# A change to a kernel

A Trainium2 kernel in raw Bass. Each change is traced through the code before it is run; then its result is given, and at the end why.

## The inputs

The reference program's inputs, by name, type and shape:

~~~text
x: float32 [8, 128, 256]
ctx_2048: float32 [8, 128, 256]
L0_attn_Wq: float32 [1024, 256]
L0_attn_Wk: float32 [2048, 256]
L0_attn_Wv: float32 [2048, 256]
L0_attn_Wb: float32 [16, 256]
L0_attn_Wa: float32 [8, 256]
L0_attn_Wg: float32 [1024, 256]
L0_attn_Wo: float32 [256, 1024]
L0_attn_A_log: float32 [8]
L0_attn_dt_bias: float32 [8]
L0_attn_conv_q: float32 [1024, 4]
L0_attn_conv_k: float32 [2048, 4]
L0_attn_conv_v: float32 [2048, 4]
L0_attn_o_norm_w: float32 [128]
L0_xattn_time_decay: float32 [256]
L0_xattn_time_first: float32 [256]
L0_ffn_gate_w: float32 [12, 256]
L0_ffn_w1: float32 [12, 32, 256]
L0_ffn_w2: float32 [12, 256, 32]
L0_ffn_w3: float32 [12, 32, 256]
~~~

## The kernel

This version passes the check below. Parts that the changes do not touch are left out, as marked.

~~~python
from contextlib import ExitStack
import numpy as np
import concourse.bass as bass
from concourse import mybir
ALU = mybir.AluOpType
ACT = mybir.ActivationFunctionType
AX = mybir.AxisListType.X
F32 = mybir.dt.float32
BF16 = mybir.dt.bfloat16
P = 128
B, L, C = 8, 128, 256
H, D, NH, TAPS = 8, 128, 2, 4
KC = C // P
CH = 2 * B
BLK = 32
SUB = 16
NB = P // SUB
E_, F_ = 12, 32
HID = E_ * F_
HT = HID // P
CAP = -(-(B * L * 5) // (E_ * 4))
BIG = 1e30
KQ = 3 * P
UNITS = [(t, half) for half in range(2) for t in (1, 2, 0)] + [(t, half) for t in (3, 4) for half in range(2)]
NU = len(UNITS)
RING = 4
FEW = 3
class Signal:
    def __init__(self, sem, names, step=1, credit=0):
        self.sem, self.names, self.step, self.credit = sem, names, step, credit
        self.per = len(names) * step
        self.seen = 0
    def at(self, name, rnd=0):
        return (rnd + self.credit) * self.per + (self.names.index(name) + 1) * self.step
    def next(self, name):
        assert self.names[self.seen % len(self.names)] == name, (name, self.names[self.seen % len(self.names)])
        self.seen += 1
        return self.sem
PREP = ([("dt0", "S"), ("dt1", "S"), ("dt2", "S"), ("cs", "S"), ("nrm", "V")]
        + [(n, "V") for i in range(4) for n in (f"e1_{2 * i}", f"e1_{2 * i + 1}", f"e2_{i}")] + [(f"vt{i}", "V") for i in range(4)])
SOLVE = ([("ga0", "S"), ("ga1", "S"), ("ta", "S"), ("tb", "V"), ("lt", "S"), ("ly", "V"), ("mt0", "S"), ("mt1", "S"), ("my0", "V"), ("my1", "V")]
         + [("w1_0", "S"), ("w1_1", "S"), ("r2_0", "V"), ("r2_1", "V"), ("w2_0", "S"), ("w2_1", "S")]
         + [("o0", "V"), ("o1", "V"), ("ot0", "S"), ("ot1", "S")] + [(f"wo{i}", "V") for i in range(4)])
SCALAR_ORDER = ("+0 +1 -0 ga0 +2 -1 ga1 +3 -2 q0 dt0 +4 -3 dt1 dt2 +5 -4 +6 -5 q1 +7 -6 cs +8 -7 +9 -8 -9 ta nr yd lt "
                "mt0 mt1 w1_0 w1_1 w2_0 w2_1 sq0 sq1 rt ot0 ot1").split()
VECTOR_ORDER = ("u u u u u u u u u u u u u u u s u s s u s s u s s u s s u s s u s s u s s u s s u s s u s s u s s u "
                "s s u s s s s s u xa u tb xc rb e1_0 e1_1 ly e2_0 e1_2 e1_3 e2_1 my0 e1_4 my1 e1_5 rq e2_2 e1_6 r2_0 "
                "e1_7 r2_1 e2_3 vt0 vt1 vt2 on0 ms0 vt3 on1 ms1 rf wo0 wo1 wo2 wo3").split()
TENSOR_ORDER = ("0 1 2 ga0 dt0 3 ga1 dt1 4 5 dt2 6 ca 7 cs 8 nrm 9 ta tb e1_0 lt e1_1 ly e2_0 e1_2 mt0 e1_3 mt1 e2_1 "
                "my0 e1_4 my1 e1_5 w1_0 e2_2 w1_1 e1_6 r2_0 e1_7 r2_1 e2_3 w2_0 vt0 w2_1 vt1 o0 vt2 o1 vt3 ot0 ot1 "
                "wo0 wo1 wo2 wo3").split()
E_STEPS = " ".join(f"e1_{2 * i} e1_{2 * i + 1} e2_{i}" for i in range(4))
FIRST_SCALAR_ORDER = "+0 +1 +2 -0 +3 -1 +4 -2 q0 +5 -3 -4 -5 q1 +6 dt0 dt1 dt2 cs +7 nr -6 +8 -7 +9 -8 -9".split()
FIRST_VECTOR_ORDER = ("u " * 24 + "rb rq " + "u " * 6 + E_STEPS + " vt0 vt1 vt2 vt3").split()
FIRST_TENSOR_ORDER = ("0 1 2 3 4 5 dt0 dt1 dt2 6 ca cs 7 nrm 8 9 " + E_STEPS + " vt0 vt1 vt2 vt3").split()
class Ring:
    def __init__(self, banks, tiles, filled, emptied):
        self.banks, self.names, self.by, self.filled_sem = banks, [n for n, _ in tiles], dict(tiles), filled
        self.fills = Signal(filled, self.names)
        self.empties = {e: Signal(emptied[e], [n for n in self.names if self.by[n] == e], credit=1) for e in "VS"}
    def tile(self, name):
        return self.banks[self.names.index(name) % FEW]
    def emptied(self, name):
        return self.empties[self.by[name]]
    def before(self, name):
        i = self.names.index(name)
        if i >= FEW:
            return self.names[i - FEW], 0
        return self.names[max(j for j in range(len(self.names)) if j % FEW == i)], 1
def rep(ap, axis, n):
    shape = list(ap.shape)
    assert shape[axis] == 1
    shape[axis] = n
    return ap.broadcast_to(shape)
def build(nc, x, ctxt, w_qkv, w_gate, conv_w, w_ba, w_o, a_log, dt_bias, o_norm, t_decay, t_first,
          gate_w, w13, w2, consts, masks, y_init, expand, out):
    with ExitStack() as ctx:
        scope = [ctx]
        def sb(name, shape, dt=F32):
            return scope[0].enter_context(nc.sbuf_tensor(name, shape, dt))
        def sem(name):
            return ctx.enter_context(nc.semaphore(name))
# ... lines 83 to 130 left out
        nr = sb("nr", [P, 24])
        rb = sb("rb", [P, CH])
# ... lines 133 to 159 left out
        T_ = [P, KC, B, L]
# ... lines 161 to 180 left out
        G = sb("G", [P, HT, B * L])
        blocks = nc.dram_tensor("blocks", (NB * CH, SUB, SUB), F32, kind="Internal").ap()
        solved = nc.dram_tensor("solved", (NB * CH, SUB, SUB), F32, kind="Internal").ap()
        bank = [ctx.enter_context(nc.psum_tensor(f"bank{i}", [P, 512], F32)) for i in range(8)]
        def dg(par, ch):
            return AM1s[par][:, ch, 0:P] if ch < B else AM2s[par][:, ch - B, 64:192]
        s_x = [Signal(sem(f"x_loaded_{i}"), ["x"], 16) for i in range(2)]
        s_first = Signal(sem("first_inputs_loaded"), ["constants", "w_ba"], 16)
        s_ld = Signal(sem("loaded"), ["inputs"], 16)
        N_LD = 9
# ... lines 191 to 198 left out
        post = Ring(bank[3:6], SOLVE, sem("solve_tile_filled"), {"V": sem("vector_emptied_solve_tile"), "S": sem("scalar_emptied_solve_tile")})
# ... lines 200 to 219 left out
        PRE_D = (["var"] + ["xn" + str(b) for b in range(B)] + [f"xt{i}" for i in range(4)] + ["bparity", "gz", "gl"])
# ... lines 221 to 224 left out
        UH = [(t, f) for f in range(2) for t in range(HT)]
        NUH = len(UH)
        POST_P = ([f"k{i}" for i in range(4)] + [f"v{i}" for i in range(4)] + ["z0", "z1"]
# ... lines 228 to 230 left out
        POST_A = (["sdev2", "k1", "k3", "v0", "v1", "v2", "v3"] + [f"{n}{cc}" for cc in range(KC) for n in ("e1b", "e2b", "e1", "e2")]
# ... lines 232 to 234 left out
        POST_D = (["var2"] + [f"n{b}" for b in range(B)] + ["k0", "k2"]
# ... lines 236 to 245 left out
        def _(sp):
# ... lines 247 to 255 left out
            def load_projection(h):
                src = w_qkv[bass.ds(h, 1)] if not isinstance(h, int) else w_qkv[h:h + 1]
                sp.dma_start(wq[:, :, :, :], src.rearrange("o p k t n -> (o p) k t n")).then_inc(s_w.next("w"), 16)
            def load_convolution(h):
                src = conv_w[bass.ds(h, 1)] if not isinstance(h, int) else conv_w[h:h + 1]
                sp.dma_start(cw[:, :, :], src.rearrange("o p t n -> (o p) t n")).then_inc(s_cw.next("cw"), 16)
            def load_gate(h):
                src = w_gate[bass.ds(h, 1)] if not isinstance(h, int) else w_gate[h:h + 1]
                sp.dma_start(wg[:, :, :], src.rearrange("o p k n -> (o p) k n")).then_inc(s_wg.next("wg"), 16)
            def load_out(h):
                src = w_o[bass.ds(h, 1)] if not isinstance(h, int) else w_o[h:h + 1]
                sp.dma_start(wo[:, :], src.rearrange("o p n -> (o p) n")).then_inc(s_wo.next("wo"), 16)
            def gather(h, par):
                AM = AMs[par][:, :, :].rearrange("p b (c n) -> p b c n", n=P)
                for c, name in enumerate(("e1_7", "e2_3")):
                    sp.wait_ge(prep.emptied(name).sem, prep.emptied(name).at(name, h))
                    for q in range(NB):
                        r = slice(SUB * q, SUB * q + SUB)
                        dst = blocks[CH * q + B * c:CH * q + B * c + B].rearrange("b k i -> k b i")
                        sp.dma_start(dst, AM[r, :, 4 * c, r]).then_inc(s_sc.next(f"{c}{q}"), 16)
                sp.wait_ge(s_sc.sem, s_sc.at(f"1{NB - 1}", h))
                sp.dma_start(Bl[:, :, :], blocks[:, :, :]).then_inc(s_bl.next("b"), 16)
            def start_solve():
                sp.dma_start(Yl[:, :, :], y_init).then_inc(s_yi.next("yi"), 16)
            def scatter(h, loads, more):
                sp.wait_ge(s_so.sem, s_so.at(f"{SUB - 2}s", h))
                sp.dma_start(solved[:, :, :], Yl[:, :, :]).then_inc(s_sd.next("y"), 16)
                sp.wait_ge(s_z.sem, s_z.at("z", h - 1))
                sp.wait_ge(s_sd.sem, s_sd.at("y", h))
                for q in range(NB):
                    dst = Yc[SUB * q:SUB * q + SUB, :, SUB * (q % 2):SUB * (q % 2) + SUB]
                    sp.dma_start(dst, solved[CH * q:CH * q + CH].rearrange("c r i -> r c i")).then_inc(s_yc.next(str(q)), 16)
                if more:
                    start_solve()
                if loads:
                    sp.wait_ge(s_pro.sem, s_pro.at(f"u{NU - 1}", h + 1))
                    load_projection(h + 2)
                    sp.wait_ge(s_cv.sem, s_cv.at(f"u{NU - 1}_3", h + 1))
                    load_convolution(h + 2)
            def phase(h, par, loads):
                gather(h, par)
                if not (isinstance(h, int) and h == 0):
                    sp.wait_ge(post.fills.sem, post.fills.at("ga1", h - 1))
                load_gate(h)
                if not (isinstance(h, int) and h == 0):
                    sp.wait_ge(post.fills.sem, post.fills.at("wo3", h - 1))
                load_out(h)
                scatter(h, loads, not (isinstance(h, int) and h == H - 1))
            load_projection(0)
            load_convolution(0)
            for dst, src in loads:
                sp.dma_start(dst, src).then_inc(s_ld.sem, 16)
            start_solve()
            sp.wait_ge(s_cv.sem, s_cv.at(f"u{NU - 1}_3", 0))
            load_projection(1)
            load_convolution(1)
# ... lines 312 to 317 left out
            phase(H - 1, 1, False)
            sp.wait_ge(post.fills.sem, post.fills.at("wo3", H - 1))
            sp.dma_start(ctk[:, :, :], ctxt.rearrange("b l c -> l b c")).then_inc(s_ctx.next("ctx"), 16)
            sp.dma_start(sW13[:, :, :, :], w13).then_inc(s_ctx.next("w13"), 16)
# ... lines 322 to 327 left out
        def _(pool):
# ... lines 329 to 340 left out
            def decay_rows(h):
                hs = bass.ds(h, 1) if not isinstance(h, int) else slice(h, h + 1)
                g.tensor_tensor(Gb[:, :, :], rep(lower.rearrange("p (o l) -> p o l", o=1), 1, B), rep(gl[:, :, hs], 2, L), ALU.mult).then_inc(s_gb.next("gb"), 1)
            decay_rows(0)
            with pool.Fori(0, H - 1) as h:
                pool.wait_ge(prep.fills.sem, prep.fills.at("dt2", h))
                decay_rows(h + 1)
                pool.wait_ge(post.fills.sem, post.fills.at("ly", h))
                pool.wait_ge(s_yd.sem, s_yd.at("yd", h))
                g.tensor_tensor(Yc[:, :, SUB:BLK], T16[:, :, SUB:BLK], T16[:, :, SUB:BLK], ALU.add).then_inc(s_z.next("z"), 1)
            pool.wait_ge(post.fills.sem, post.fills.at("wo3", H - 1))
            g.memset(Pp[:, :, :, 0:1], -1e38)
            g.memset(Aa[:, :, :, 0:1], 0.0)
# ... lines 354 to 370 left out
        def _(act):
# ... lines 372 to 379 left out
            def gates():
                act.wait_ge(s_ld.sem, 16 * N_LD)
                act.wait_ge(s_preP.sem, s_preP.at("ba"))
                a(bsig[:, :, :, :], bank[3][:, 0:256].rearrange("p (c n h) -> p c n h", n=2, h=H), ACT.Sigmoid).then_inc(s_preA.next("sig"), 1)
                act.wait_ge(s_preD.sem, s_preD.at("gz"))
                a(sm[1][:, :, :], sm[1][:, :, :], ACT.Exp, scale=-1.0).then_inc(s_preA.next("gexp"), 1)
                a(al[:, :], al[:, :], ACT.Exp)
                a(wdec[:, :], td[:, :], ACT.Exp).then_inc(s_preA.next("aexp"), 1)
            def tap(u, h):
                t, _ = UNITS[u]
                act.wait_ge(s_pro.sem, s_pro.at(f"u{u}", h))
                if u >= RING:
                    act.wait_ge(s_si.sem, s_si.at(f"u{u - RING}", h))
                else:
                    last = max(w for w in range(NU) if w % RING == u)
                    act.wait_ge(s_si.sem, s_si.at(f"u{last}", h - 1))
                a(acc[:, u % RING, :, :], bank[6 + u % 2][:, :].rearrange("p (b l) -> p b l", b=4), ACT.Copy,
                  scale=cw[:, t, 3:4]).then_inc(s_tap.next(f"u{u}"), 1)
# ... lines 398 to 410 left out
            def squares(i, h):
                bs = slice(4 * i, 4 * i + 4)
                act.wait_ge(s_si.sem, s_si.at(f"u{3 * i + 2}", h))
                a(sq[:, bs, :], kq[:, bs, :], ACT.Square).then_inc(s_sq.next(str(i)), 1)
            def decay(name, h):
                act.wait_ge(prep.fills.sem, prep.fills.at(name, h))
                if name == "cs":
                    a(colsum[:, :], prep.tile("cs")[:, 0:P], ACT.Copy).then_inc(prep.emptied("cs").next("cs"), 1)
                    return
                if name == "dt2":
                    ps = prep.tile("dt2")[:, :].rearrange("p (b l) -> p b l", b=B)
                    a(DT2[:, :, 0:64], ps, ACT.Exp)
                    a(DT2[:, :, 64:192].rearrange("p b (l n) -> p b l n", n=NH),
                      rep(ps.rearrange("p b (l o) -> p b l o", o=1), 3, NH), ACT.Exp).then_inc(prep.emptied("dt2").next("dt2"), 1)
                    return
                i = int(name[2])
                bs = slice(4 * i, 4 * i + 4)
                ps = prep.tile(name)[:, :].rearrange("p (b l) -> p b l", b=4)
# ... lines 429 to 432 left out
            def take(name, h, dst, func, rows=slice(0, P), split=4):
                act.wait_ge(post.fills.sem, post.fills.at(name, h))
                return a(dst, post.tile(name)[rows, :].rearrange("p (b d) -> p b d", b=split), func)
            def solve_step(name, h):
                k = int(name[-1]) if name[-1].isdigit() else 0
                bs = slice(4 * k, 4 * k + 4)
                if name[:2] == "ga":
                    take(name, h, gate[:, bs, :], ACT.Silu).then_inc(post.emptied(name).next(name), 1)
                elif name == "ta":
                    act.wait_ge(post.fills.sem, post.fills.at(name, h))
                    a(T16[:, :, 0:SUB], post.tile(name)[:, 0:CH * SUB].rearrange("p (c n) -> p c n", c=CH), ACT.Copy).then_inc(post.emptied(name).next(name), 1)
                elif name == "lt":
                    act.wait_ge(s_yd.sem, s_yd.at("yd", h))
                    take(name, h, T32[32:64, :, :], ACT.Copy, slice(32, 64), CH)
                    take(name, h, T32[96:128, :, :], ACT.Copy, slice(96, 128), CH).then_inc(post.emptied(name).next(name), 1)
                elif name == "yd":
                    act.wait_ge(s_xc.sem, s_xc.at("xc", h))
                    for q in range(4):
                        r = slice(BLK * q, BLK * q + BLK)
                        ins = a(Yd[r, :, BLK * q:BLK * q + BLK], Yc[r, :, :], ACT.Copy)
                        if q < 2:
                            a(Xd[r, :, BLK * q:BLK * q + BLK], Xc[r, :, :], ACT.Copy)
                    ins.then_inc(s_yd.next("yd"), 1)
                elif name[:2] == "mt":
                    take(name, h, T64[64:128, 8 * k:8 * k + 8, :], ACT.Copy, slice(64, 128), 8).then_inc(post.emptied(name).next(name), 1)
                elif name[:2] in ("w1", "w2"):
                    W = W1 if name[:2] == "w1" else W2
                    take(name, h, W[:, bs, :], ACT.Copy).then_inc(post.emptied(name).next(name), 1)
                elif name[:2] == "sq":
                    take(f"o{k}", h, sqO[:, bs, :], ACT.Square).then_inc(s_so2.next(str(k)), 1)
                elif name == "rt":
                    act.wait_ge(s_ms.sem, s_ms.at("1", h))
                    a(f2[:, :], f1[:, :], ACT.Sqrt).then_inc(s_rt.next("rt"), 1)
                elif name[:2] == "ot":
                    act.wait_ge(post.fills.sem, post.fills.at(name, h))
                    a(oTh[:, 512 * k:512 * k + 512], post.tile(name)[:, :], ACT.Copy, scale=onw[:, 0:1]).then_inc(post.emptied(name).next(name), 1)
            def phase(h, now, new):
                if new:
                    act.wait_ge(s_cw.sem, s_cw.at("cw", h + 1))
                for step in SCALAR_ORDER if now else FIRST_SCALAR_ORDER:
                    if step[0] == "+":
                        if new:
                            tap(int(step[1:]), h + 1)
                            if step == "+1" and not now:
                                gates()
                    elif step[0] == "-":
                        if new:
                            silu(int(step[1:]), h + 1)
                    elif step[:2] in ("dt", "cs"):
                        if new:
                            decay(step, h + 1)
                    elif step == "nr":
                        if new:
                            act.wait_ge(prep.emptied("nrm").sem, prep.emptied("nrm").at("nrm", h + 1))
                            a(nr[:, :], ss[:, :], ACT.Sqrt).then_inc(s_nr.next("nr"), 1)
                    elif step[0] == "q":
                        if new:
                            squares(int(step[1:]), h + 1)
                    elif now:
                        solve_step(step, h)
            phase(-1, False, True)
            with act.Fori(0, H - 1) as h:
                phase(h, True, True)
            phase(H - 1, True, False)
            act.wait_ge(s_pd.sem, s_pd.at("var2"))
            a(sdev[:, :], rstd[:, :], ACT.Sqrt).then_inc(s_pa.next("sdev2"), 1)
            for i in (1, 3):
# ... lines 500 to 524 left out
            def hidden(n):
                t, f = UH[n]
                act.wait_ge(s_pp.sem, s_pp.at(f"h{n}"))
                a(G[:, t, 512 * f:512 * f + 512], bank[2 * (n % 2)][:, :], ACT.Copy)
                a(h3[:, n % 2, :], bank[2 * (n % 2) + 1][:, :], ACT.Copy).then_inc(s_pa.next(f"c{n}"), 1)
# ... lines 530 to 537 left out
        def _(dve):
# ... lines 539 to 541 left out
            def lk(ins):
                c[0] += 1
                ins.then_inc(s_ch, 1)
                dve.wait_ge(s_ch, c[0])
# ... lines 546 to 566 left out
            def gates():
                dve.wait_ge(s_first.sem, s_first.at("w_ba"))
                dve.wait_ge(s_ld.sem, 16 * N_LD)
                v.tensor_copy(segb[:, :, :], cst[:, 4:6, :])
                ts(futb[:, :], lower, BIG, -BIG, ALU.mult, ALU.add)
                dve.wait_ge(s_preA.sem, s_preA.at("sig"))
                lk(tt(beta[:, :, :], bsig[:, :, 1, :], bsig[:, :, 0, :], ALU.subtract))
                lk(stt(beta[:, :, :], beta[:, :, :], cm[:, 0:1], bsig[:, :, 0, :], ALU.mult, ALU.add))
                ts(beta[:, :, :], beta[:, :, :], 2.0, None, ALU.mult).then_inc(s_preD.next("bparity"), 1)
                zz, ez, ra, r2, po = sm
                lk(tt(zz[:, :, :], bank[5][:, 0:24 * B].rearrange("p (b h) -> p b h", b=B)[:, :, 16:24], rep(dtb[:, :].rearrange("p (o h) -> p o h", o=1), 1, B), ALU.add))
                lk(ts(ez[:, :, :], zz[:, :, :], -1.0, None, ALU.mult))
                tt(ez[:, :, :], zz[:, :, :], ez[:, :, :], ALU.max).then_inc(s_preD.next("gz"), 1)
                dve.wait_ge(s_preA.sem, s_preA.at("gexp"))
                lk(ts(ra[:, :, :], ez[:, :, :], 2.0, None, ALU.add))
                lk(v.reciprocal(ra[:, :, :], ra[:, :, :]))
                lk(tt(ra[:, :, :], ra[:, :, :], ez[:, :, :], ALU.mult))
                lk(tt(r2[:, :, :], ra[:, :, :], ra[:, :, :], ALU.mult))
                lk(ts(po[:, :, :], r2[:, :, :], 2.0 / 17, 2.0 / 15, ALU.mult, ALU.add))
                for k in (13, 11, 9, 7, 5, 3, 1):
                    lk(tt(po[:, :, :], po[:, :, :], r2[:, :, :], ALU.mult))
                    lk(ts(po[:, :, :], po[:, :, :], 2.0 / k, None, ALU.add))
                lk(tt(po[:, :, :], po[:, :, :], ra[:, :, :], ALU.mult))
                lk(stt(po[:, :, :], zz[:, :, :], 0.0, po[:, :, :], ALU.max, ALU.add))
                dve.wait_ge(s_preA.sem, s_preA.at("aexp"))
                lk(stt(gl[:, :, :], po[:, :, :], -1.0, rep(al[:, :].rearrange("p (o h) -> p o h", o=1), 1, B), ALU.mult, ALU.mult))
                ts(wdec[:, :], wdec[:, :], -1.0, None, ALU.mult).then_inc(s_preD.next("gl"), 1)
            def conv(u, s, h):
                t, _ = UNITS[u]
                if s == 1:
                    dve.wait_ge(s_tap.sem, s_tap.at(f"u{u}", h))
                else:
                    dve.wait_ge(s_cv.sem, s_cv.at(f"u{u}_{s - 1}", h))
                ps = bank[6 + u % 2][:, :].rearrange("p (b l) -> p b l", b=4)
                w = acc[:, u % RING, :, s:L]
                stt(w, ps[:, :, 0:L - s], cw[:, t, 3 - s:4 - s], w, ALU.mult, ALU.add).then_inc(s_cv.next(f"u{u}_{s}"), 1)
            def prepare(name, h, par):
                rq, rq2, Vn, AM1, AM2 = rqs[par], rq2s[par], Vn2[par], AM1s[par], AM2s[par]
                if name == "rb":
                    dve.wait_ge(prep.fills.sem, prep.fills.at("nrm", h))
                    by_token = prep.tile("nrm")[:, 0:P].rearrange("p (g j) -> p j g", g=4)[:, 0:6, :]
                    ts(ss[:, :].rearrange("p (j g) -> p j g", g=4), by_token, 1e-24, None, ALU.max).then_inc(prep.emptied("nrm").next("nrm"), 1)
                    dve.wait_ge(prep.emptied("nrm").sem, prep.emptied("nrm").at("nrm", h))
                    v.reciprocal(ri[:, :], ss[:, 0:CH]).then_inc(s_c2.next("ri"), 1)
                    dve.wait_ge(s_c2.sem, s_c2.at("ri", h))
                    hs = bass.ds(h, 1) if not isinstance(h, int) else slice(h, h + 1)
                    tt(rb[:, :], ri[:, :], beta[:, :, hs].rearrange("p c o -> p (c o)"), ALU.mult).then_inc(s_c2.next("rb"), 1)
                    dve.wait_ge(s_c2.sem, s_c2.at("rb", h))
                elif name == "rq":
                    dve.wait_ge(s_nr.sem, s_nr.at("nr", h))
                    v.reciprocal(rq[:, :], nr[:, CH:24]).then_inc(s_c2.next("rr"), 1)
                    dve.wait_ge(s_c2.sem, s_c2.at("rr", h))
                    ts(rq[:, :], rq[:, :], float(D) ** -0.5, None, ALU.mult).then_inc(s_c2.next("rq"), 1)
                    dve.wait_ge(s_c2.sem, s_c2.at("rq", h))
                    stt(rq2[:, :], rq[:, :], 1.0 / D, rq[:, :], ALU.mult, ALU.mult)
                elif name[:2] == "e1":
                    b = int(name[3])
                    if b % 4 == 0:
                        n = f"dt{b // 4}"
                        dve.wait_ge(prep.emptied(n).sem, prep.emptied(n).at(n, h))
                    dve.wait_ge(prep.fills.sem, prep.fills.at(name, h))
                    stt(AM1[:, b, :], prep.tile(name)[:, 0:KQ], rb[:, b:b + 1], DT1[:, b, :], ALU.mult, ALU.mult).then_inc(prep.emptied(name).next(name), 1)
                elif name[:2] == "e2":
                    i = int(name[3])
                    if i == 0:
                        dve.wait_ge(prep.emptied("dt2").sem, prep.emptied("dt2").at("dt2", h))
                    dve.wait_ge(prep.fills.sem, prep.fills.at(name, h))
                    for k, b in enumerate((2 * i, 2 * i + 1)):
                        ins = stt(AM2[:, b, :], prep.tile(name)[:, 192 * k:192 * k + 192], rb[:, B + b:B + b + 1], DT2[:, b, :], ALU.mult, ALU.mult)
                    ins.then_inc(prep.emptied(name).next(name), 1)
                else:
                    i = int(name[2])
                    dve.wait_ge(prep.fills.sem, prep.fills.at(name, h))
                    tt(Vn[:, 4 * i:4 * i + 4, :], prep.tile(name)[:, :].rearrange("p (c d) -> p c d", c=4),
                       rep(nr[:, 4 * i:4 * i + 4].rearrange("p (c o) -> p c o", o=1), 2, D), ALU.mult).then_inc(prep.emptied(name).next(name), 1)
            def substitute(k, h):
                rows, cols = k + 1, SUB - 1 - k
                if k == 0:
                    dve.wait_ge(s_yi.sem, s_yi.at("yi", h))
                    dve.wait_ge(s_bl.sem, s_bl.at("b", h))
                else:
                    dve.wait_ge(s_so.sem, s_so.at(f"{k - 1}s", h))
                t = tmp[:, 0:rows * cols].rearrange("p (r i) -> p r i", r=rows)
                tt(t, rep(Yl[:, 0:rows, k:k + 1], 2, cols), rep(Bl[:, k:k + 1, k + 1:SUB], 1, rows), ALU.mult).then_inc(s_so.next(f"{k}m"), 1)
            def subtract(k, h):
                rows, cols = k + 1, SUB - 1 - k
                t = tmp[:, 0:rows * cols].rearrange("p (r i) -> p r i", r=rows)
                dve.wait_ge(s_so.sem, s_so.at(f"{k}m", h))
                y = Yl[:, 0:rows, k + 1:SUB]
                tt(y, y, t, ALU.subtract).then_inc(s_so.next(f"{k}s"), 1)
            def solve_step(name, h, par):
                rq, rq2, Vn = rqs[par], rq2s[par], Vn2[par]
                k = int(name[-1]) if name[-1].isdigit() else 0
                bs = slice(4 * k, 4 * k + 4)
                if name[:2] in ("tb", "ly", "my", "r2", "wo"):
                    dve.wait_ge(post.fills.sem, post.fills.at(name, h))
                    done = post.emptied(name).next(name)
                if name == "xa":
                    dve.wait_ge(s_yc.sem, s_yc.at(str(NB - 1), h))
                    v.transpose(Xc[:, :, :].rearrange("p c n -> p (c n)"), Yc[:, :, :].rearrange("p c n -> p (c n)")).then_inc(s_xa.next("xa"), 1)
                elif name == "tb":
                    y = Yc[:, :, SUB:BLK]
                    tt(y, y, post.tile(name)[:, 0:CH * SUB].rearrange("p (c n) -> p c n", c=CH), ALU.subtract).then_inc(done, 1)
                elif name == "xc":
                    dve.wait_ge(post.emptied("tb").sem, post.emptied("tb").at("tb", h))
                    v.transpose(Xc[:, :, :].rearrange("p c n -> p (c n)"), Yc[:, :, :].rearrange("p c n -> p (c n)")).then_inc(s_xc.next("xc"), 1)
                elif name == "ly":
                    ps = post.tile("ly")[:, :].rearrange("p (c n) -> p c n", c=CH)
                    ts(Yd[0:32, :, 32:64], ps[0:32], -1.0, None, ALU.mult)
                    ts(Xd[32:64, :, 0:32], ps[32:64], -1.0, None, ALU.mult)
                    ts(Yd[64:96, :, 96:128], ps[64:96], -1.0, None, ALU.mult).then_inc(done, 1)
                elif name[:2] == "my":
                    ts(Yd[0:64, 8 * k:8 * k + 8, 64:128], post.tile(name)[0:64, :].rearrange("p (c n) -> p c n", c=8), -1.0, None, ALU.mult).then_inc(done, 1)
                elif name[:2] == "r2":
                    tt(R2[:, bs, :], Vn[:, B + 4 * k:B + 4 * k + 4, :], post.tile(name)[:, :].rearrange("p (b d) -> p b d", b=4), ALU.subtract).then_inc(done, 1)
                elif name[:2] == "wo":
                    for j in range(2):
                        xx = xres[:, 2 * k + j, :]
                        ins = stt(xx, post.tile(name)[:, C * j:C * j + C], f4[:, 2 * k + j:2 * k + j + 1], xx, ALU.mult, ALU.add)
                    ins.then_inc(done, 1)
                elif name[:2] == "ms":
                    dve.wait_ge(s_so2.sem, s_so2.at(str(k), h))
                    v.reduce_sum(f3[:, bs], sqO[:, bs, :], axis=AX).then_inc(s_c4.next(f"s{k}"), 1)
                    dve.wait_ge(s_c4.sem, s_c4.at(f"s{k}", h))
                    tt(f3[:, bs], f3[:, bs], rq2[:, bs], ALU.mult).then_inc(s_c4.next(f"m{k}"), 1)
                    dve.wait_ge(s_c4.sem, s_c4.at(f"m{k}", h))
                    ts(f1[:, bs], f3[:, bs], 1e-5, None, ALU.add).then_inc(s_ms.next(str(k)), 1)
                elif name == "rf":
                    dve.wait_ge(s_rt.sem, s_rt.at("rt", h))
                    v.reciprocal(f4[:, :], f2[:, :]).then_inc(s_c4.next("r"), 1)
                    dve.wait_ge(s_c4.sem, s_c4.at("r", h))
                    tt(f4[:, :], f4[:, :], rq[:, :], ALU.mult).then_inc(s_c4.next("f"), 1)
                    dve.wait_ge(s_c4.sem, s_c4.at("f", h))
                elif name[:2] == "on":
                    if k == 0:
                        dve.wait_ge(post.emptied("ga1").sem, post.emptied("ga1").at("ga1", h))
                    dve.wait_ge(s_so2.sem, s_so2.at(str(k), h))
                    tt(On[:, bs, :], post.tile(f"o{k}")[:, :].rearrange("p (b d) -> p b d", b=4), gate[:, bs, :],
                       ALU.mult).then_inc(post.emptied(f"o{k}").next(f"o{k}"), 1)
            def phase(h, par, now, new):
                steps = [(u, s) for u in range(NU) for s in (1, 2, 3)] if new else []
                rounds = [(f, k) for k in range(SUB - 1) for f in (substitute, subtract)] if now else []
                for step in VECTOR_ORDER if now else FIRST_VECTOR_ORDER:
                    if step == "s":
                        if rounds:
                            f, k = rounds.pop(0)
                            f(k, h)
                    elif step == "u":
                        if steps:
                            conv(*steps.pop(0), h + 1)
                            if len(steps) == 3 * NU - 6 and not now:
                                gates()
                    elif step[:2] in ("rb", "rq", "e1", "e2", "vt"):
                        if new:
                            prepare(step, h + 1, 1 - par)
                    elif now:
                        solve_step(step, h, par)
                assert not steps and not rounds
            phase(-1, 1, False, True)
            phase(0, 0, True, True)
            with dve.Fori(0, (H - 2) // 2) as i:
                phase(2 * i + 1, 1, True, True)
                phase(2 * i + 2, 0, True, True)
            phase(H - 1, 1, True, False)
            c2 = [0]
            def ln(ins):
                c2[0] += 1
                ins.then_inc(s_dpost, 1)
                dve.wait_ge(s_dpost, c2[0])
            def norm(var, sdevn, first):
                for b in range(B):
                    i = v.bn_stats(st[:, b, :], xres[:, b, :])
                ln(i)
                for b in range(B):
                    i = v.bn_aggr(mv[:, b, :], st[:, b, :])
                ln(i)
                ts(rstd[:, :], mv[:, :, 1], 1e-5, None, ALU.add).then_inc(s_pd.next(var), 1)
                dve.wait_ge(s_pa.sem, s_pa.at(sdevn))
                ln(v.reciprocal(rstd[:, :], sdev[:, :]))
                for b in range(B):
                    ts(xn2[:, b, :], xres[:, b, :], mv[:, b, 0:1], rstd[:, b:b + 1], ALU.subtract, ALU.mult).then_inc(s_pd.next(f"{first}{b}"), 1)
            dve.wait_ge(post.emptied("wo3").sem, post.emptied("wo3").at("wo3", H - 1))
            norm("var2", "sdev2", "n")
            for i in (0, 2):
# ... lines 751 to 754 left out
            for cc in range(KC):
# ... lines 756 to 762 left out
                dve.wait_ge(s_pd.sem, s_pd.at(f"q{cc}"))
                tt(d3[:, cc], Pp[:, cc, :, 0:L], d5[:, cc], ALU.subtract).then_inc(s_pd.next(f"q1{cc}"), 1)
                stt(d4[:, cc], kT2[:, cc], tf[:, cc:cc + 1], d5[:, cc], ALU.add, ALU.subtract).then_inc(s_pd.next(f"q2{cc}"), 1)
            for cc in range(KC):
# ... lines 767 to 795 left out
            def over_e(t):
                return rep(t[:, :].rearrange("p (b o) -> p b o", o=1), 2, E_)
# ... lines 798 to 807 left out
            def largest(probs, mx, onehot):
                ln(v.reduce_max(r8[mx][:, :], probs, axis=AX))
                ln(tt(e1_, probs, over_e(r8[mx]), ALU.is_equal))
                ln(tt(e1_, e1_, rk, ALU.mult))
                ln(v.reduce_max(r8[3][:, :], e1_, axis=AX))
                ln(tt(onehot, rk, over_e(r8[3]), ALU.is_equal))
# ... lines 814 to 845 left out
        def _(pe):
            mm = nc.tensor.matmul
            def carry(ps):
                mm(ps[:, 0:1], segb[:, 0, :], segb[:, 0, 0:1], start=True, stop=True)
            def tr(o, i):
                return nc.tensor.transpose(o, i, ident)
# ... lines 852 to 864 left out
            def gates():
                pe.wait_ge(s_preA.sem, s_preA.at("ba1"))
                for ch in range(CH):
                    half, b = ch // B, ch % B
                    t0 = (NH * b + half) * P
                    nc.tensor.transpose(bank[3][:, 16 * ch:16 * ch + 16], stepT[:, t0:t0 + P], ident[0:16, 0:16])
                for b in range(B):
                    ins = nc.tensor.transpose(bank[5][:, 24 * b:24 * b + 24], baT[:, L * b:L * b + L], ident[0:24, 0:24])
                ins.then_inc(s_preP.next("ba"), 1)
                pe.wait_ge(s_preG.sem, 1)
            def project(u, h):
                t, half = UNITS[u]
                if u == 0:
                    pe.wait_ge(s_w.sem, s_w.at("w", h))
                if u >= 2:
                    pe.wait_ge(s_cv.sem, s_cv.at(f"u{u - 2}_3", h))
                else:
                    pe.wait_ge(s_cv.sem, s_cv.at(f"u{NU - 2 + u}_3", h - 1))
                for cc in range(KC):
                    ins = mm(bank[6 + u % 2][:, :], wq[:, cc, t, :], xnT[:, cc, 512 * half:512 * half + 512], start=cc == 0, stop=cc == KC - 1)
                ins.then_inc(s_pro.next(f"u{u}"), 1)
            def fill(ring, name, h):
                old, ago = ring.before(name)
                pe.wait_ge(ring.emptied(old).sem, ring.emptied(old).at(old, h - ago))
                return ring.tile(name)
            def prepare(name, h):
                if name == "dt0":
                    pe.wait_ge(s_gb.sem, s_gb.at("gb", h))
                elif name == "ca":
                    pe.wait_ge(s_sq.sem, s_sq.at("0", h))
                elif name == "cs":
                    pe.wait_ge(s_sq.sem, s_sq.at("1", h))
                elif name == "nrm":
                    pe.wait_ge(prep.emptied("cs").sem, prep.emptied("cs").at("cs", h))
                elif name == "e1_0":
                    pe.wait_ge(s_si.sem, s_si.at("u5", h))
                elif name == "vt0":
                    pe.wait_ge(s_si.sem, s_si.at(f"u{NU - 1}", h))
                ps = prep.tile(name) if name == "cs" else fill(prep, "cs" if name == "ca" else name, h)
                i = int(name[-1]) if name[-1].isdigit() else 0
                if name in ("ca", "cs"):
                    half = int(name == "cs")
                    if not half:
                        carry(ps)
                    for k, n in enumerate((0, 2, 1)):
                        j = 2 * k + half
                        for g in range(4):
                            ins = mm(ps[BLK * g:BLK * g + BLK, 0:P], sel[:, 31 - j:63 - j], sq[:, 4 * half + g, P * n:P * n + P],
                                     start=not half and k == 0, stop=half == 1 and k == 2, tile_position=(0, BLK * g))
                elif name == "nrm":
                    ins = tr(ps[:, 0:P], colsum[:, :])
                elif name == "dt2":
                    o = ps[:, :].rearrange("p (b l) -> p b l", b=B)
                    mm(o, seg[:, 1, :], Gb[:, :, 64:L], start=True, stop=False)
                    ins = mm(o, segb[:, 1, :], rep(futb[:, 64:L].rearrange("p (o l) -> p o l", o=1), 1, B), start=False, stop=True)
                elif name[:2] == "dt":
                    o = ps[:, :].rearrange("p (b l) -> p b l", b=4)
                    mm(o, seg[:, 0, :], Gb[:, 4 * i:4 * i + 4, :], start=True, stop=False)
                    ins = mm(o, segb[:, 0, :], rep(futb[:, :].rearrange("p (o l) -> p o l", o=1), 1, 4), start=False, stop=True)
                elif name[:2] == "e1":
                    ins = mm(ps[:, 0:KQ], kq[:, i, 0:P], kq[:, i, :], start=True, stop=True)
                elif name[:2] == "e2":
                    for k, b in enumerate((2 * i, 2 * i + 1)):
                        ins = mm(ps[:, 192 * k:192 * k + 192], kq[:, b, 2 * P:3 * P], kq[:, b, 192:KQ], start=True, stop=True)
                else:
                    for k in range(4):
                        half, b = (4 * i + k) // B, (4 * i + k) % B
                        ins = tr(ps[:, P * k:P * k + P], vT[:, b, P * half:P * half + P])
                if name != "ca":
                    ins.then_inc(prep.fills.next(name), 1)
            def made(name, h):
                s = post.emptied(name)
                pe.wait_ge(s.sem, s.at(name, h))
            def solve_step(name, h, par):
                k = int(name[-1]) if name[-1].isdigit() else 0
                AM1, AM2, Vn = AM1s[par], AM2s[par], Vn2[par]
# ... lines 941 to 943 left out
                elif name == "ta":
                    pe.wait_ge(s_xa.sem, s_xa.at("xa", h))
                elif name == "tb":
                    made("ta", h)
                elif name == "lt":
                    pe.wait_ge(s_xc.sem, s_xc.at("xc", h))
                elif name == "ly":
                    made("lt", h)
                elif name == "mt0":
                    made("ly", h)
                    pe.wait_ge(s_yd.sem, s_yd.at("yd", h))
                elif kind == "my":
                    made(f"mt{k}", h)
# ... lines 957 to 1009 left out
                else:
                    for c in range(4):
# ... lines 1012 to 1024 left out
                        else:
                            mm(o, AM1[:, b, P:2 * P], W1[:, b, :], start=True, stop=False)
                            ins = mm(o, AM2z[par][:, b, 0:P], W2[:, b, :], start=False, stop=True)
                ins.then_inc(post.fills.next(name), 1)
            def phase(h, par, now, new):
                for step in TENSOR_ORDER if now else FIRST_TENSOR_ORDER:
                    if step.isdigit():
                        if new:
                            project(int(step), h + 1)
                            if step == "1" and not now:
                                gates()
                    elif step in prep.names or step == "ca":
                        if new:
                            prepare(step, h + 1)
                    elif now:
                        solve_step(step, h, par)
            phase(-1, 1, False, True)
            phase(0, 0, True, True)
            with pe.Fori(0, (H - 2) // 2) as i:
                phase(2 * i + 1, 1, True, True)
                phase(2 * i + 2, 0, True, True)
            phase(H - 1, 1, True, False)
            def transposes(name, src, bk, ready):
                for i in range(4):
                    for k in range(4):
                        b = 4 * (i % 2) + k
                        ready(b)
                        ins = tr(bank[bk + i][:, P * k:P * k + P], src[:, b, P * (i // 2):P * (i // 2) + P])
                    ins.then_inc(s_pp.next(f"{name}{i}"), 1)
            pe.wait_ge(post.emptied("wo3").sem, post.emptied("wo3").at("wo3", H - 1))
            transposes("k", xn2, 0, lambda b: pe.wait_ge(s_pd.sem, s_pd.at(f"n{b}")))
            pe.wait_ge(s_ctx.sem, s_ctx.at("w2"))
# ... lines 1057 to 1071 left out
            def hidden(n):
                t, f = UH[n]
                if n >= 2:
                    pe.wait_ge(s_pa.sem, s_pa.at(f"c{n - 2}"))
                for m in range(2):
                    for cc in range(KC):
                        ins = mm(bank[2 * (n % 2) + m][:, :], sW13[:, cc, m, P * t:P * t + P], xnT[:, cc, 512 * f:512 * f + 512], start=cc == 0, stop=cc == KC - 1)
                ins.then_inc(s_pp.next(f"h{n}"), 1)
            def weights(n):
                t, f = UH[n]
                if n >= 2:
                    pe.wait_ge(s_pd.sem, s_pd.at(f"p{n - 2}"))
                mm(bank[4 + n % 2][:, :], e_rep[0:E_, t, :], wT[:, 512 * f:512 * f + 512], start=True, stop=True).then_inc(s_pp.next(f"e{n}"), 1)
# ... lines 1085 to 1117 left out
def kernel(x, ctx_2048, L0_attn_Wq, L0_attn_Wk, L0_attn_Wv, L0_attn_Wb, L0_attn_Wa, L0_attn_Wg, L0_attn_Wo, L0_attn_A_log,
# ... lines 1119 to 1122 left out
    def rows(a):
        return np.asarray(a).T.reshape(KC, P, -1).transpose(1, 0, 2)
    def spread(a, n):
        return np.broadcast_to(np.asarray(a).reshape(1, n), (P, n))
# ... lines 1127 to 1154 left out
    for name, a in arrays.items():
        a = np.ascontiguousarray(a)
        ins[f"in_{name}"] = a
        args.append(nc.dram_tensor(f"in_{name}", a.shape, F32, kind="ExternalInput").ap())
    args.append(nc.dram_tensor("out_0", (B, L, C), F32, kind="ExternalOutput").ap())
# ... lines 1160 to 1163 left out
~~~

## The check

Each version is built for the chip and then run in the instruction-level simulator with its race detector on. The run must end, and the outputs must be finite and agree with the reference within bounds. A version can fail by a data race, a semaphore race, a deadlock, NaN or inf, wrong values, a read of memory that it has not written, or a refusal by the build. The simulator fills memory that was never written with NaN and refuses most reads of bytes that still belong to an earlier tile. The race detector takes semaphore waits and drains, with what follows from them, as order. Queue order serves between TensorE's matmuls and transposes, except in the row-tile case below; on another engine it does not order a compute instruction's write after an earlier compute instruction's read, whatever the distance. It also counts as data races, when nothing orders them, two engines on one PSUM bank and 32-partition quadrant, reads included; two matmuls from different row tiles of one tiling mode into one bank and quadrant; and two Pool instructions in which different Q7 cores both read or both write the same 16 partitions, the cores being counted from each operand's start partition. A wait on an engine's compute instruction covers its earlier compute instructions. Most reads of SBUF or PSUM bytes last written under another tensor's name are refused, padding included.

## Change 1, to the kernel above

~~~diff
--- before.py
+++ after.py
@@ -41,14 +41,14 @@
 SOLVE = ([("ga0", "S"), ("ga1", "S"), ("ta", "S"), ("tb", "V"), ("lt", "S"), ("ly", "V"), ("mt0", "S"), ("mt1", "S"), ("my0", "V"), ("my1", "V")]
          + [("w1_0", "S"), ("w1_1", "S"), ("r2_0", "V"), ("r2_1", "V"), ("w2_0", "S"), ("w2_1", "S")]
          + [("o0", "V"), ("o1", "V"), ("ot0", "S"), ("ot1", "S")] + [(f"wo{i}", "V") for i in range(4)])
-SCALAR_ORDER = ("+0 +1 -0 ga0 +2 -1 ga1 +3 -2 q0 dt0 +4 -3 dt1 dt2 +5 -4 +6 -5 q1 +7 -6 cs +8 -7 +9 -8 -9 ta nr yd lt "
-                "mt0 mt1 w1_0 w1_1 w2_0 w2_1 sq0 sq1 rt ot0 ot1").split()
-VECTOR_ORDER = ("u u u u u u u u u u u u u u u s u s s u s s u s s u s s u s s u s s u s s u s s u s s u s s u s s u "
-                "s s u s s s s s u xa u tb xc rb e1_0 e1_1 ly e2_0 e1_2 e1_3 e2_1 my0 e1_4 my1 e1_5 rq e2_2 e1_6 r2_0 "
-                "e1_7 r2_1 e2_3 vt0 vt1 vt2 on0 ms0 vt3 on1 ms1 rf wo0 wo1 wo2 wo3").split()
-TENSOR_ORDER = ("0 1 2 ga0 dt0 3 ga1 dt1 4 5 dt2 6 ca 7 cs 8 nrm 9 ta tb e1_0 lt e1_1 ly e2_0 e1_2 mt0 e1_3 mt1 e2_1 "
-                "my0 e1_4 my1 e1_5 w1_0 e2_2 w1_1 e1_6 r2_0 e1_7 r2_1 e2_3 w2_0 vt0 w2_1 vt1 o0 vt2 o1 vt3 ot0 ot1 "
-                "wo0 wo1 wo2 wo3").split()
+SCALAR_ORDER = ("+0 w1_0' w1_1' +1 -0 +2 -1 w2_0' +3 w2_1' -2 q0 +4 sq0' sq1' -3 dt0 dt1 dt2 rt' +5 -4 ot0' ot1' ga0 "
+                "ga1 +6 -5 q1 ta +7 -6 yd lt cs +8 -7 mt0 mt1 +9 nr -8 -9").split()
+VECTOR_ORDER = ("u u r2_0' r2_1' s s s s s s s s s s s s s s s s s s s s s s s s s s s s s s u u u u u u u u on0' "
+                "ms0' on1' ms1' u u u u rf' wo0' wo1' wo2' wo3' u u u u xa u u tb xc u u ly u u u u my0 my1 u u u u "
+                "rb rq e1_0 e1_1 e2_0 e1_2 e1_3 e2_1 e1_4 e1_5 e2_2 e1_6 e1_7 e2_3 vt0 vt1 vt2 vt3").split()
+TENSOR_ORDER = ("0 w1_0' w1_1' 1 r2_0' dt0 r2_1' 2 w2_0' dt1 w2_1' 3 o0' dt2 o1' 4 ot0' ot1' 5 wo0' wo1' wo2' wo3' "
+                "ga0 ga1 6 ca ta tb 7 lt cs 8 ly nrm mt0 mt1 9 my0 my1 e1_0 e1_1 e2_0 e1_2 e1_3 e2_1 e1_4 e1_5 e2_2 "
+                "e1_6 e1_7 e2_3 vt0 vt1 vt2 vt3").split()
 E_STEPS = " ".join(f"e1_{2 * i} e1_{2 * i + 1} e2_{i}" for i in range(4))
 FIRST_SCALAR_ORDER = "+0 +1 +2 -0 +3 -1 +4 -2 q0 +5 -3 -4 -5 q1 +6 dt0 dt1 dt2 cs +7 nr -6 +8 -7 +9 -8 -9".split()
 FIRST_VECTOR_ORDER = ("u " * 24 + "rb rq " + "u " * 6 + E_STEPS + " vt0 vt1 vt2 vt3").split()
@@ -277,7 +277,7 @@
                 sp.dma_start(Bl[:, :, :], blocks[:, :, :]).then_inc(s_bl.next("b"), 16)
             def start_solve():
                 sp.dma_start(Yl[:, :, :], y_init).then_inc(s_yi.next("yi"), 16)
-            def scatter(h, loads, more):
+            def scatter(h, more):
                 sp.wait_ge(s_so.sem, s_so.at(f"{SUB - 2}s", h))
                 sp.dma_start(solved[:, :, :], Yl[:, :, :]).then_inc(s_sd.next("y"), 16)
                 sp.wait_ge(s_z.sem, s_z.at("z", h - 1))
@@ -287,20 +287,21 @@
                     sp.dma_start(dst, solved[CH * q:CH * q + CH].rearrange("c r i -> r c i")).then_inc(s_yc.next(str(q)), 16)
                 if more:
                     start_solve()
+            def phase(h, par, loads):
+                first, last = isinstance(h, int) and h == 0, isinstance(h, int) and h == H - 1
+                gather(h, par)
+                if not first:
+                    sp.wait_ge(post.fills.sem, post.fills.at("ga1", h - 1))
+                load_gate(h)
+                scatter(h, not last)
+                if not first:
+                    sp.wait_ge(post.fills.sem, post.fills.at("wo3", h - 1))
+                load_out(h)
                 if loads:
                     sp.wait_ge(s_pro.sem, s_pro.at(f"u{NU - 1}", h + 1))
                     load_projection(h + 2)
                     sp.wait_ge(s_cv.sem, s_cv.at(f"u{NU - 1}_3", h + 1))
                     load_convolution(h + 2)
-            def phase(h, par, loads):
-                gather(h, par)
-                if not (isinstance(h, int) and h == 0):
-                    sp.wait_ge(post.fills.sem, post.fills.at("ga1", h - 1))
-                load_gate(h)
-                if not (isinstance(h, int) and h == 0):
-                    sp.wait_ge(post.fills.sem, post.fills.at("wo3", h - 1))
-                load_out(h)
-                scatter(h, loads, not (isinstance(h, int) and h == H - 1))
             load_projection(0)
             load_convolution(0)
             for dst, src in loads:
@@ -466,14 +467,14 @@
                 elif name[:2] == "ot":
                     act.wait_ge(post.fills.sem, post.fills.at(name, h))
                     a(oTh[:, 512 * k:512 * k + 512], post.tile(name)[:, :], ACT.Copy, scale=onw[:, 0:1]).then_inc(post.emptied(name).next(name), 1)
-            def phase(h, now, new):
+            def phase(h, old, now, new):
                 if new:
                     act.wait_ge(s_cw.sem, s_cw.at("cw", h + 1))
-                for step in SCALAR_ORDER if now else FIRST_SCALAR_ORDER:
+                for step in SCALAR_ORDER if old or now else FIRST_SCALAR_ORDER:
                     if step[0] == "+":
                         if new:
                             tap(int(step[1:]), h + 1)
-                            if step == "+1" and not now:
+                            if step == "+1" and not (old or now):
                                 gates()
                     elif step[0] == "-":
                         if new:
@@ -488,12 +489,17 @@
                     elif step[0] == "q":
                         if new:
                             squares(int(step[1:]), h + 1)
+                    elif step[-1] == "'":
+                        if old:
+                            solve_step(step[:-1], h - 1)
                     elif now:
                         solve_step(step, h)
-            phase(-1, False, True)
-            with act.Fori(0, H - 1) as h:
-                phase(h, True, True)
-            phase(H - 1, True, False)
+            phase(-1, False, False, True)
+            phase(0, False, True, True)
+            with act.Fori(1, H - 1) as h:
+                phase(h, True, True, True)
+            phase(H - 1, True, True, False)
+            phase(H, True, False, False)
             act.wait_ge(s_pd.sem, s_pd.at("var2"))
             a(sdev[:, :], rstd[:, :], ACT.Sqrt).then_inc(s_pa.next("sdev2"), 1)
             for i in (1, 3):
@@ -703,10 +709,10 @@
                     dve.wait_ge(s_so2.sem, s_so2.at(str(k), h))
                     tt(On[:, bs, :], post.tile(f"o{k}")[:, :].rearrange("p (b d) -> p b d", b=4), gate[:, bs, :],
                        ALU.mult).then_inc(post.emptied(f"o{k}").next(f"o{k}"), 1)
-            def phase(h, par, now, new):
+            def phase(h, par, old, now, new):
                 steps = [(u, s) for u in range(NU) for s in (1, 2, 3)] if new else []
                 rounds = [(f, k) for k in range(SUB - 1) for f in (substitute, subtract)] if now else []
-                for step in VECTOR_ORDER if now else FIRST_VECTOR_ORDER:
+                for step in VECTOR_ORDER if old or now else FIRST_VECTOR_ORDER:
                     if step == "s":
                         if rounds:
                             f, k = rounds.pop(0)
@@ -714,20 +720,24 @@
                     elif step == "u":
                         if steps:
                             conv(*steps.pop(0), h + 1)
-                            if len(steps) == 3 * NU - 6 and not now:
+                            if len(steps) == 3 * NU - 6 and not (old or now):
                                 gates()
                     elif step[:2] in ("rb", "rq", "e1", "e2", "vt"):
                         if new:
                             prepare(step, h + 1, 1 - par)
+                    elif step[-1] == "'":
+                        if old:
+                            solve_step(step[:-1], h - 1, 1 - par)
                     elif now:
                         solve_step(step, h, par)
                 assert not steps and not rounds
-            phase(-1, 1, False, True)
-            phase(0, 0, True, True)
+            phase(-1, 1, False, False, True)
+            phase(0, 0, False, True, True)
             with dve.Fori(0, (H - 2) // 2) as i:
-                phase(2 * i + 1, 1, True, True)
-                phase(2 * i + 2, 0, True, True)
-            phase(H - 1, 1, True, False)
+                phase(2 * i + 1, 1, True, True, True)
+                phase(2 * i + 2, 0, True, True, True)
+            phase(H - 1, 1, True, True, False)
+            phase(H, 0, True, False, False)
             c2 = [0]
             def ln(ins):
                 c2[0] += 1
@@ -1026,24 +1036,28 @@
                             mm(o, AM1[:, b, P:2 * P], W1[:, b, :], start=True, stop=False)
                             ins = mm(o, AM2z[par][:, b, 0:P], W2[:, b, :], start=False, stop=True)
                 ins.then_inc(post.fills.next(name), 1)
-            def phase(h, par, now, new):
-                for step in TENSOR_ORDER if now else FIRST_TENSOR_ORDER:
+            def phase(h, par, old, now, new):
+                for step in TENSOR_ORDER if old or now else FIRST_TENSOR_ORDER:
                     if step.isdigit():
                         if new:
                             project(int(step), h + 1)
-                            if step == "1" and not now:
+                            if step == "1" and not (old or now):
                                 gates()
                     elif step in prep.names or step == "ca":
                         if new:
                             prepare(step, h + 1)
+                    elif step[-1] == "'":
+                        if old:
+                            solve_step(step[:-1], h - 1, 1 - par)
                     elif now:
                         solve_step(step, h, par)
-            phase(-1, 1, False, True)
-            phase(0, 0, True, True)
+            phase(-1, 1, False, False, True)
+            phase(0, 0, False, True, True)
             with pe.Fori(0, (H - 2) // 2) as i:
-                phase(2 * i + 1, 1, True, True)
-                phase(2 * i + 2, 0, True, True)
-            phase(H - 1, 1, True, False)
+                phase(2 * i + 1, 1, True, True, True)
+                phase(2 * i + 2, 0, True, True, True)
+            phase(H - 1, 1, True, True, False)
+            phase(H, 0, True, False, False)
             def transposes(name, src, bk, ready):
                 for i in range(4):
                     for k in range(4):
~~~

### Trace

1. Diff hunks, in order.
- The three ORDER strings gain primed steps (`w1_0'` to `wo3'`): the back half of a head's solve is issued one phase later. `post` (bank[3:6]), `prep`, gate, W1, W2, On, f1 to f4 and oTh are touched in time only.
- SP: `scatter` loses `loads`. `load_out(h)`, with its `wo3` wait, and the next-head loads now follow `scatter`.
- Scalar: `phase` gains `old`; primed steps call `solve_step(step[:-1], h - 1)`. Phase 0 is peeled, `Fori(1, H - 1)` follows, and `phase(H, True, False, False)` is added.
- Vector and Tensor: the same, with parity `1 - par` for old steps.
- No shape, bank or tensor is added.

2. Does the dispatch misread a primed name? Vector tests `step[:2] in ("rb", "rq", "e1", "e2", "vt")`; `r2`, `rf`, `wo`, `on` and `ms` fall through to the prime test. On Scalar, `sq0'` and `rt'` match none of `+`, `-`, `dt`, `cs`, `nr`, `q`. On Tensor, primed names are not in `prep.names`. The prime is stripped before `int(name[-1])`.

3. Do the `next` asserts hold? Tensor fills run from w1_0 to wo3, then ga0 to my1, a rotation of SOLVE's 24 names; phase 0 issues ga0 to my1 first. Scalar empties w1, w1, w2, w2, ot, ot, ga0, ga1, ta, lt, mt0, mt1; Vector empties r2, r2, o0, o1, wo0-3, tb, ly, my0, my1. Both are the same cycles. PREP names keep their order on all three engines.

4. Parity: phase 1 has par 1, and its old head 0 uses 1 - 1 = 0, where head 0 was prepared. Phase 8 has par 0, and head 7 uses 1. Both are right.

5. Could preparing head h+1 overwrite parity buffers that old head h-1 still reads? `e1_0` on Vector waits on `prep.fills`, whose matmul is issued after `wo3'` on Tensor. The skill's TensorE page says matmuls complete in program order, so the AM reads are finished. `rq` is written after `rf'`, whose last read is followed by `dve.wait_ge(s_c4.sem, s_c4.at("f", h))`. These reuses close.

6. Is Yd rewritten while w1' or w2' still reads it? Scalar's `yd` follows `w2_1'`, which waits for that Tensor fill. The matmul lines are left out, but the fill comes after both groups. Gate: `ga0` follows `ot1'`, whose ring fill, at index 19, waits for index 16 (o0); bank order alone puts on0' first. For on1', wo0's fill at index 20 waits for index 17 (o1), and ga0's own bank waits on wo1 (index 21), filled later. This reuse is ordered too.

7. SP: `load_out(h)` waits for `wo3` of h-1, now produced in phase h; its consumer is phase h+1. `scatter(h)` precedes it and needs only the rounds and `z` of h-1. No cycle runs through SP by itself.

8. Vector's count of conv steps must be 3·10 = 30. The `u` runs are 2, 8, 4, 4, 2, 2, 4, 4, which add up to 30. Before `rf'` there are 2 + 8 + 4 = 14.

9. Run phase 1 (old head 0, now head 1, new head 2), the first in which all three flags are true. Vector does conv u0_1 and u0_2 after tap 0; then r2', fed by Tensor's w1' and Scalar's first two primed steps; then the 30 substitution rounds, fed by the gather of head 1; then 8 convs, u0_3 through u3_1. Tensor's project 2 needs u0_3 and project 3 needs u1_3, both available by then. Scalar's `+3` follows `w2_0'`, which follows project 2. This part runs.

10. Next, `on0'` and `on1'` need sq0' and sq1'. Scalar reaches them through `-2 q0 +4`; silu 2 concerns u2, finished at the ninth conv, and project 4 needs only `u2_3`. Tensor's o1' needs w2_0 emptied. Vector then does ms0' and ms1' and four more convs: u3_2, u3_3, u4_1, u4_2. That makes 14, so u4_3 is the fifteenth and has not been issued.

11. Vector now takes `rf' wo0' wo1' wo2' wo3'` and only afterwards the next `u`. `rf'` needs `rt'`; Scalar gets there by `-3` (u3_3 is done), dt0 to dt2 and `rt'`. So `rf'` passes and Vector stands at the wo steps.

12. What does Scalar do after `rt'`? Its order is `rt' +5 -4 ot0' ot1'`. `+5` needs project 5, which waits for `u3_3`, and that is done. `-4` is the silu of unit 4. Its body is left out in part; does it need u4_3? The convolution accumulates three taps into `acc[:, u % RING, ...]` and signals `u{u}_{s}`. The activation of unit 4 consumes that finished sum, so a correct silu must wait for `u4_3`; every printed order, including FIRST_SCALAR_ORDER, places `-u` as that consumer. On that reading Scalar stops at `-4`.

13. Can u4_3 be issued? It stands behind `wo3'` on Vector. `dve.wait_ge(post.fills.sem, post.fills.at(name, h))` for wo1' needs Tensor's fill of wo1. `fill` uses `ring.before`: index 21 - 3 = 18, which is `ot0`, emptied by Scalar's `ot0'` with `post.emptied(name).next(name)`. Scalar issues `ot0'` only after `-4`. The cycle is: Scalar `-4` waits for conv u4_3; Vector's u4_3 is queued behind `wo1'`; `wo1'` waits for Tensor's wo1; wo1 waits for Scalar's `ot0'`, queued behind `-4`.

14. Does anything break the cycle? Engine streams wait in order, and no other engine increments those names. Phase 0 skips the primed steps, so it escapes; phases 7 and 8 have new False and skip the convs. Phase 1 meets it on every schedule. In the earlier order, VECTOR_ORDER put all 30 convs before `xa`, well before any `wo`, so it had no such cycle.

15. Remaining: Scalar's dt writes to DT1 and DT2 follow fills that wait on vt1 to vt3 emptied by Vector, after its e1 and e2 reads of the previous head. No earlier race appears.

16. Weighing: dispatch, ring order, parity and the SP moves hold up. The order of Vector's fifteenth conv against `wo'`, with Scalar's `-4` ahead of `ot0'`, forms a wait cycle that is certain once silu 4 awaits u4_3. The one gap is silu's unprinted wait. The forecast is a hang in phase 1.

Verdict before the run: it deadlocks (chance of passing: 5 in 100).

### Result

The version deadlocked.

~~~text
DeadlockException: Deadlock detected!
simulate(): machine quiescent with 8 timeline(s) still parked — deadlock:
  Core 0: ACT waits for DVE, DVE waits for PE, PE waits for ACT.
  The program has branches, so an instruction said to be still to come may never run.
  Core 0: ACT is stuck at I-815 (Activation, kernel.py:411): convolution_step_done (Sem109) is 104 and must be >= 105. DVE I-1469 (TensorScalarPtr, kernel.py:608) adds 1 on each pass of its loop, and DVE is stuck in that loop at I-1712; 59 more instructions would add to it.
  Core 0: DVE is stuck at I-1712 (TensorScalarPtr, kernel.py:691): solve_tile_filled (Sem114) is 20 and must be >= 21. PE I-3444 (Matmult, kernel.py:1028) adds 1 on each pass of its loop, and PE is stuck in that loop at I-3574; 85 more instructions would add to it.
  Core 0: PE is stuck at I-3574 (EventSemaphore, just before kernel.py:1019): scalar_emptied_solve_tile (Sem116) is 22 and must be >= 23. ACT I-705 (Activation, kernel.py:436) adds 1 on each pass of its loop, and ACT is stuck in that loop at I-815; 29 more instructions would add to it.
  Core 0: PL is stuck at I-462 (EventSemaphore, just before kernel.py:351): solve_tile_filled (Sem114) is 20 and must be >= 30. PE I-3444 (Matmult, kernel.py:1028) adds 1 on each pass of its loop, and PE is stuck in that loop at I-3574; 85 more instructions would add to it.
  ... the rest is left out
~~~

## Trying a fix

Steps 12 and 13 found this cycle. ACT at 104 lacks the 105th convolution step, u4_3; DVE at 20 lacks fill 21, wo0', one step before step 13's wo1'. PE at 22 needs 23, ot0' emptied. A repair must free ot0' and ot1' from silu 4; reordering Scalar does so.

~~~diff
--- before.py
+++ after.py
@@ -42,5 +42,5 @@
          + [("w1_0", "S"), ("w1_1", "S"), ("r2_0", "V"), ("r2_1", "V"), ("w2_0", "S"), ("w2_1", "S")]
          + [("o0", "V"), ("o1", "V"), ("ot0", "S"), ("ot1", "S")] + [(f"wo{i}", "V") for i in range(4)])
-SCALAR_ORDER = ("+0 w1_0' w1_1' +1 -0 +2 -1 w2_0' +3 w2_1' -2 q0 +4 sq0' sq1' -3 dt0 dt1 dt2 rt' +5 -4 ot0' ot1' ga0 "
+SCALAR_ORDER = ("+0 w1_0' w1_1' +1 -0 +2 -1 w2_0' +3 w2_1' -2 q0 +4 sq0' sq1' -3 dt0 dt1 dt2 rt' +5 ot0' ot1' -4 ga0 "
                 "ga1 +6 -5 q1 ta +7 -6 yd lt cs +8 -7 mt0 mt1 +9 nr -8 -9").split()
 VECTOR_ORDER = ("u u r2_0' r2_1' s s s s s s s s s s s s s s s s s s s s s s s s s s s s s s u u u u u u u u on0' "
~~~

Scalar now empties ot0 and ot1 before silu 4, so Tensor can fill wo0 to wo3, Vector can take them and then issue u4_3. The names of each signal keep their order. Followed to the end of phase 1, the later convolutions, ta to my1 and the preparation find their producers ahead of them. The remaining risk is a race the deadlock hid, perhaps over a buffer read in left-out lines; gate, Yd and the parity buffers look ordered. Chance of passing: 86 in 100.

The patched version passed the check.

The run confirms that emptying `ot0` and `ot1` ahead of silu 4 clears the cycle and that no race was behind it; the patched version was not run on a chip. It cures the fault, giving up only silu 4's place ahead of those copies. "A repair must free ot0'" is too strong: a fifteenth `u` before `rf'` would also do, by the printed orders. "105th convolution step" likely counts a credit round of 30: `u4_3` is the 75th issued.

## Why change 1 failed

Scalar's silu 4 waits for `u4_3`, which Vector has queued behind `wo0'`. Vector waits there for Tensor's `wo0`, and Tensor waits for Scalar to empty `ot0`, which Scalar has queued behind silu 4. Each engine's stream waits in order, so none of the three can go on. This comes from the code and the message. Step 14 names what protected the kernel before: all convolutions stood ahead of any `wo` on Vector, so a silu ahead of `ot0` on Scalar could always finish. A chip would hang too (not run); the Trainium skill's page "Debugging Trainium Hangs" names an unsatisfiable set of semaphore waits as a usual cause.

The trace in hindsight. The forecast was right. Steps 10 to 13 decided it: 14 convolutions before `rf'`, and `-4` ahead of `ot0'`.

Step 13 is right that `u4_3` is queued behind `wo1'`, but false in putting the block there, in "`wo1'` waits for Tensor's wo1": Vector stopped one tile earlier, at `wo0`. The ring slot of `wo0` waits for `o1`, index 17, so the blocking wait on `ot0` is likely the data wait in unprinted lines, not ring reuse. The patched version frees `ot0` for either wait.

Step 14 is false in "put all 30 convs before `xa`": 29 stand before it and one between `xa` and `tb`; still all precede any `wo`.

Step 12 rested on silu's unprinted wait; the message bears that reading out.

To carry over. When hand-written per-engine orders are rearranged, count for each consumer on one engine how many producer steps the other engine has issued before its next blocking step, and follow each block back until it ends or returns.
